# A change to a kernel

A Trainium2 kernel in raw Bass. Each change is traced through the code before it is run; then its result is given, and at the end why.

## The inputs

The reference program's inputs, by name, type and shape:

~~~text
x: float32 [8, 100, 1024]
ctx_4096: float32 [8, 361, 1024]
mask_1x1xSxS2_ff0: float32 [1, 1, 100, 361]
g_xattn: float32 [2]
g_ffn: float32 [2]
L0_xattn_Wq: float32 [1536, 1024]
L0_xattn_Wk: float32 [384, 1024]
L0_xattn_Wv: float32 [384, 1024]
L0_xattn_Wo: float32 [1024, 1536]
L0_ffn_W: float32 [1024, 1024]
L0_ffn_b: float32 [1024]
L0_ffn_Wq: float32 [256, 1024]
L0_ffn_Wk: float32 [256, 1024]
L0_ffn_A: float32 [8, 16, 1024]
L0_ffn_Bm: float32 [8, 1024, 16]
L1_xattn_Wq: float32 [4096, 1024]
L1_xattn_Wk: float32 [1024, 1024]
L1_xattn_Wv: float32 [1024, 1024]
L1_xattn_Wo: float32 [1024, 4096]
L1_xattn_q_norm_w: float32 [128]
L1_xattn_k_norm_w: float32 [128]
L1_ffn_W_res: float32 [16, 1024]
L1_ffn_W_pre: float32 [4, 1024]
L1_ffn_W_post: float32 [4, 1024]
L1_ffn_H_res_base: float32 [4, 4]
L1_ffn_H_pre_base: float32 [4]
L1_ffn_H_post_base: float32 [4]
L1_ffn_gate: float32 [1]
L1_ffn_W_branch: float32 [256, 256]
~~~

## The kernel

This version passes the check below. Parts that the changes do not touch are left out, as marked.

~~~python
from contextlib import ExitStack
import concourse.bass as bass
from concourse import mybir
F32 = mybir.dt.float32
F32R = mybir.dt.float32r
ALU = mybir.AluOpType
ACT = mybir.ActivationFunctionType
AX = mybir.AxisListType
P = 128
B, S, D = 8, 100, 1024
T = B * S
HT = T // 2
NC = D // P
KEYS = 361
KR, KC = 121, 3
# ... lines 16 to 18 left out
HG = 4
KV0, KV1 = G0 * HD0, G1 * HD1
RMS_EPS = 1e-5
BANK = 512
BANKS = 4
FIRST = 1
DMA_FIRST = 16
def allocators(nc, stack, stage):
    def sb(name, shape, dtype=F32):
        return stack.enter_context(nc.sbuf_tensor(f"{stage}_{name}", shape, dtype))
    def ps(name, shape):
        return stack.enter_context(nc.psum_tensor(f"{stage}_{name}", shape, F32))
    sems = []
    def sem(name):
        sems.append(nc.alloc_semaphore(f"{stage}_{name}"))
        return sems[-1]
# ... lines 35 to 42 left out
def project_context_layer1(nc, io, scratch):
    HALF = KV1 // 2
    NGROUP = KC * 2
    HH = HALF // HD1
    RAW = 4
    EARLY = 4
    with ExitStack() as stack:
        sb, ps, sem = allocators(nc, stack, "context1")
        w_raw = sb("w_raw", [P, RAW, KV1])
# ... lines 52 to 67 left out
        eps = sb("eps", [P, 1])
        ident = sb("ident", [P, P])
        one = sb("one", [P, 1])
        ps_rows = ps("ps_rows", [P, 4, BANK])
        ps_turn = ps("ps_turn", [P, 2, BANK])
# ... lines 73 to 78 left out
        w_lo_done = sem("w_lo_done")
# ... lines 80 to 93 left out
        turned = sem("turned")
        turn_read = sem("turn_read")
# ... lines 96 to 100 left out
        w_load = [w_load0, w_load1, w_load2, w_load3]
# ... lines 102 to 171 left out
            def batch(b, next_batch):
                act.wait_ge(turned, FIRST + b * G1)
                for n in range(NGROUP):
                    act.wait_ge(rows_done, FIRST + b * 2 * NGROUP + n + 1)
                    act.activation(k_rows[:, n // 2, (n % 2) * HALF:(n % 2 + 1) * HALF],
                                   ps_rows[:KR, n % 4], ACT.Copy).then_inc(bank_read, 1)
                for n in range(EARLY):
                    copy_v(b, n)
                    if n == 1:
                        act.wait_ge(summed, FIRST + (b + 1) * NGROUP)
                        act.activation(k_root[:], k_sum[:], ACT.Sqrt, bias=eps[:KR], scale=1.0 / HD1
                                       ).then_inc(rooted, 1)
                for g in range(G1):
                    act.wait_ge(turned, FIRST + b * G1 + g + 1)
                    act.wait_ge(kt_store[g % 2], DMA_FIRST + (b * (G1 // 2) + g // 2) * 16)
                    act.activation(kt_out[:, g % 2], ps_turn[:, g % 2, :KEYS], ACT.Copy,
                                   scale=norm_ww[:]).then_inc(turn_read, 1)
                copy_v(b, NGROUP - 2)
                if next_batch:
                    split_next_context(b, range(NC - 1))
                copy_v(b, NGROUP - 1)
                if next_batch:
                    split_next_context(b, (NC - 1,))
# ... lines 195 to 214 left out
            def batch(b):
                dve.wait_ge(rooted, FIRST + b)
                for n in range(NGROUP):
                    kc, half = n // 2, n % 2
                    part = k_rows[:, kc, half * HALF:(half + 1) * HALF]
                    dve.wait_ge(bank_read, BANKS + b * 2 * NGROUP + n + 1)
                    dve.wait_ge(summed, FIRST + b * NGROUP + n)
                    dve.tensor_tensor(k_square[:], part, part, ALU.mult).then_inc(squared, 1)
                    dve.wait_ge(squared, b * NGROUP + n + 1)
                    at = kc * G1 + half * HH
                    dve.tensor_reduce(k_sum[:, at:at + HH], k_square[:].rearrange("p (h d) -> p h d", d=HD1),
                                      AX.X, ALU.add).then_inc(summed, 1)
                dve.wait_ge(rooted, FIRST + b + 1)
                dve.reciprocal(k_scale[:], k_root[:]).then_inc(scaled, 1)
                dve.wait_ge(scaled, b + 1)
                for kc in range(KC):
                    rows = k_rows[:, kc].rearrange("p (h d) -> p h d", d=HD1)
                    dve.tensor_tensor(rows, rows, k_scale[:, kc * G1:(kc + 1) * G1].unsqueeze(2)
                                      .to_broadcast([KR, G1, HD1]), ALU.mult).then_inc(k_normed, 1)
# ... lines 234 to 282 left out
def layer_norm(nc, io, stage, tokens, ln_hi, ln_lo, load=False):
    with ExitStack() as stack:
        sb, ps, sem = allocators(nc, stack, stage)
# ... lines 286 to 290 left out
        eps = sb("eps", [P, 1])
# ... lines 292 to 342 left out
            def roots(s):
                act.wait_ge(var_done, s + 1)
                act.activation(root[:, s * HT:(s + 1) * HT], ps_var[:, s, :HT], ACT.Sqrt, bias=eps[:]
                               ).then_inc(rooted, 1)
# ... lines 347 to 377 left out
def project_layer0(nc, io, scratch, ln_hi, ln_lo):
    RING = 7
    KN = KEYS + 1
    XK, XV = 2 * G0, B
    with ExitStack() as stack:
        sb, ps, sem = allocators(nc, stack, "context0")
        w_raw = sb("w_raw", [P, 2, KV0])
# ... lines 385 to 393 left out
        ps_out = ps("ps_out", [P, RING, BANK])
        w_load = [sem("w_load0"), sem("w_load1")]
        w_hi_done = sem("w_hi_done")
        w_lo_done = sem("w_lo_done")
# ... lines 398 to 449 left out
        def _(act):
# ... lines 451 to 455 left out
            with act.Fori(0, B // 2) as i:
                for j in range(2):
# ... lines 458 to 462 left out
                    for n, is_k, k, slot in groups(j):
# ... lines 464 to 468 left out
                        else:
                            act.wait_ge(v_store[slot], DMA_FIRST + (i * KC + (j * KC + k) // 2) * 16)
                            act.activation(v_out[:, slot], ps_out[:KR, n, 0:KV0], ACT.Copy).then_inc(bank_read, 1)
            for n in range(XK + XV):
                act.wait_ge(group_done, 2 * RING + B * RING + n + 1)
                bank = n % RING
                if n < XK:
                    act.wait_ge(kt_store[n % 2], DMA_FIRST + 16 * (B * G0 // 2 + n // 2))
                    act.activation(kt_out[:, n % 2], ps_out[:HD0, bank, 0:HT], ACT.Copy).then_inc(bank_read, 1)
                else:
                    b = n - XK
                    act.wait_ge(v_store[b % 2], DMA_FIRST + 16 * (B * KC // 2 + b // 2))
                    act.activation(v_out[:S, b % 2], ps_out[:S, bank, 0:KV0], ACT.Copy).then_inc(bank_read, 1)
        @block.vector
        def _(dve):
            for i in range(NW):
                hi, lo = (wk_hi, wk_lo) if i < NC else (wv_hi, wv_lo)
                dve.wait_ge(w_hi_done, i + 1)
                dve.tensor_tensor(lo[:, i % NC], w_raw[:, i % 2], hi[:, i % NC].bitcast(F32),
                                  ALU.subtract).then_inc(w_lo_done, 1)
            with dve.Fori(0, B // 2) as i:
                for j in range(2):
                    for c in range(NC):
                        dve.wait_ge(ctx_hi_done, (2 * i + j) * NC + c + 1)
                        dve.tensor_tensor(ctx_lo[:, j, c], ctx_raw[:, c], ctx_hi[:, j, c].bitcast(F32),
                                          ALU.subtract).then_inc(ctx_lo_done, 1)
        @block.tensor
        def _(pe):
            def product(out, left, right, wait=None):
                for c in range(NC):
                    if wait:
                        wait(c)
                    for a, b in ((0, 0), (0, 1), (1, 0)):
                        mm = pe.matmul(out, left[a](c), right[b](c), start=(c == 0 and a == b == 0),
                                       stop=(c == NC - 1 and a == 1))
                mm.then_inc(group_done, 1)
            pe.sem_inc(group_done, 2 * RING)
            with pe.Fori(0, B // 2) as i:
                for j in range(2):
                    b = 2 * i + j
                    for n, is_k, k, _ in groups(j):
                        pe.wait_ge(bank_read, b * RING + n + 1)
                        def wait(c, n=n, k=k, is_k=is_k, b=b):
                            if n == 0:
                                pe.wait_ge(ctx_lo_done, b * NC + c + 1)
                            if k == 0:
                                pe.wait_ge(w_lo_done, c + 1 + (0 if is_k else NC))
                        if is_k:
                            at = slice(k * HD0, (k + 1) * HD0)
                            product(ps_out[:HD0, n, 0:KN],
                                    (lambda c: wk_hi[:, c, at], lambda c: wk_lo[:, c, at]),
                                    (lambda c: ctx_hi[:, j, c, 0:KN], lambda c: ctx_lo[:, j, c, 0:KN]), wait)
                        else:
                            at = slice(k * KR, (k + 1) * KR)
                            product(ps_out[:KR, n, 0:KV0],
                                    (lambda c: ctx_hi[:, j, c, at], lambda c: ctx_lo[:, j, c, at]),
                                    (lambda c: wv_hi[:, c], lambda c: wv_lo[:, c]), wait)
            for n in range(XK + XV):
                pe.wait_ge(bank_read, B * RING + n + 1)
                if n < XK:
                    at, tk = slice(n // 2 * HD0, (n // 2 + 1) * HD0), slice(n % 2 * HT, (n % 2 + 1) * HT)
                    product(ps_out[:HD0, n % RING, 0:HT],
                            (lambda c: wk_hi[:, c, at], lambda c: wk_lo[:, c, at]),
                            (lambda c: ln_hi[:, c, tk], lambda c: ln_lo[:, c, tk]))
                else:
                    tk = slice((n - XK) * S, (n - XK + 1) * S)
                    product(ps_out[:S, n % RING, 0:KV0],
                            (lambda c: ln_hi[:, c, tk], lambda c: ln_lo[:, c, tk]),
                            (lambda c: wv_hi[:, c], lambda c: wv_lo[:, c]))
def attend(nc, io, scratch, tokens, ln_hi, ln_lo, layer):
    G, HD = (G0, HD0) if layer == 0 else (G1, HD1)
    ROWS = [real_rows(kc) for kc in range(KC)] + ([S] if layer == 0 else [])
    NK, NCH = sum(ROWS), len(ROWS)
    wq, wo = io["wq0"] if layer == 0 else io["wq1"], io["wo0"] if layer == 0 else io["wo1"]
# ... lines 543 to 553 stand in the diff
        sb, ps, sem = allocators(nc, stack, f"attend{layer}")
# ... lines 555 to 563 stand in the diff
        pt = sb("pt", [KR, 2, NCH, HG * S])
        neg_max = sb("neg_max", [S, P_SLOTS, HG])
        exp_bias = sb("exp_bias", [S, P_SLOTS, HG])
        exp_sum = sb("exp_sum", [S, P_SLOTS, HG])
        exp_inv = sb("exp_inv", [S, P_SLOTS, HG])
        ident = sb("ident", [P, P])
        one = sb("one", [P, 1])
        gate_in = sb("gate_in", [P, 1])
        gate = sb("gate", [P, 1])
        if layer == 1:
# ... lines 574 to 584 stand in the diff
        w_load = [sem("w_load0"), sem("w_load1")]
        w_hi_done = sem("w_hi_done")
        w_lo_done = sem("w_lo_done")
# ... lines 588 to 596 stand in the diff
        inverted = sem("inverted")
        p_ready = sem("p_ready")
        turned = sem("turned")
        turn_read = [sem("turn_read_act"), sem("turn_read_dve")]
# ... lines 601 to 607 stand in the diff
        r_turned = sem("r_turned")
        r_rooted = sem("r_rooted")
        r_ready = sem("r_ready")
        consts = sem("consts")
# ... lines 612 to 657 stand in the diff
            pool.memset(ident[:], 0.0).then_inc(consts, 1)
            pool.wait_ge(consts, 1)
            pool.affine_select(out=ident[:], in_=ident[:], compare_op=ALU.not_equal, fill=1.0,
                               base=0, pattern=[[-1, P]], channel_multiplier=1).then_inc(consts, 1)
            if layer == 1:
                pool.memset(eps[:], RMS_EPS * HD).then_inc(consts, 1)
                pool.memset(head_pick[:], 0.0).then_inc(consts, 1)
                pool.wait_ge(consts, 4)
                for h in range(HG):
# ... lines 667 to 910 stand in the diff
    EXPERTS = P // DK
    QK, TILES = 2 * EC, 2 * EC + 1 + NC
    RAW, SPLIT = 2, 4
    HB = B // 2
    with ExitStack() as stack:
        sb, ps, sem = allocators(nc, stack, "ffn")
        w_raw = sb("w_raw", [P, RAW, NC, P])
        w_hi = sb("w_hi", [P, SPLIT, NC, P], F32R)
        w_lo = sb("w_lo", [P, SPLIT, NC, P], F32R)
        bm_raw = sb("bm_raw", [P, D])
        bm_hi = sb("bm_hi", [P, D], F32R)
        bm_lo = sb("bm_lo", [P, D], F32R)
        q = sb("q", [P, EC, T])
        qk = sb("qk", [P, EC, T])
        pick = sb("pick", [P, EC, E])
        neg_max = sb("neg_max", [S, B])
        shifted = sb("shifted", [S, B, E])
        weight = sb("weight", [S, B, E])
        total = sb("total", [S, B])
        inverse = sb("inverse", [S, B])
        spread = sb("spread", [S, B, E, R])
        h = sb("h", [P, T])
        wh = sb("wh", [P, T])
        wh_hi = sb("wh_hi", [P, T], F32R)
        wh_lo = sb("wh_lo", [P, T], F32R)
        ident = sb("ident", [P, P])
        one = sb("one", [P, 1])
        gate_in = sb("gate_in", [P, 1])
        gate = sb("gate", [P, 1])
        bias = sb("bias", [P, NC])
        gated_bias = sb("gated_bias", [P, NC])
        ps_big = ps("ps_big", [P, BANKS, BANK])
        ps_score = ps("ps_score", [P, BANK])
        ps_weight = ps("ps_weight", [P, 2, BANK])
        w_load = [sem("w_load0"), sem("w_load1")]
        side_load = sem("side_load")
        w_hi_done = sem("w_hi_done")
        w_lo_done = sem("w_lo_done")
# ... lines 949 to 952 left out
        biased = sem("biased")
        gemm_done = sem("gemm_done")
        q_read = sem("q_read")
        k_read = sem("k_read")
        h_read = sem("h_read")
        o_read = sem("o_read")
        scored = sem("scored")
        softmax = sem("softmax")
        exped = sem("exped")
# ... lines 962 to 966 left out
        def half(s):
            return slice(s * HT, (s + 1) * HT)
        @block.sync
        def _(sp):
            sp.dma_start(gate_in[:], io["gf"][0]).then_inc(side_load, 16)
            sp.dma_start(bias[:], io["bT"]).then_inc(side_load, 16)
            sp.dma_start(bm_raw[:], io["bmT"]).then_inc(side_load, 16)
            for t in range(TILES):
                sp.wait_ge(w_lo_done, t + 1)
                sp.dma_start(w_raw[:, t % RAW], io["wf"][t].rearrange("p (c n) -> p c n", c=NC)
                             ).then_inc(w_load[t % RAW], 16)
        @block.gpsimd
        def _(pool):
            pool.memset(ident[:], 0.0).then_inc(consts, 1)
            pool.memset(one[:], 1.0).then_inc(consts, 1)
# ... lines 982 to 1015 left out
            def split(t):
                dve.wait_ge(w_hi_done, t + 1)
                dve.tensor_tensor(w_lo[:, t % SPLIT], w_raw[:, t % RAW], w_hi[:, t % SPLIT].bitcast(F32),
                                  ALU.subtract).then_inc(w_lo_done, 1)
# ... lines 1020 to 1117 left out
def mix_streams(nc, io, tokens, out):
    N, C = 4, D // 4
    CC = C // P
    NL = N * N + 2 * N
    TAU, ITERS, EPS_LN, EPS_RMS = 0.1, 50, 1e-5, 1.1920929e-07
    HB = B // 2
    BV = 5
    QUARTER = NC // 2
    with ExitStack() as stack:
        sb, ps, sem = allocators(nc, stack, "mix")
# ... lines 1128 to 1134 left out
        ident = sb("ident", [P, P])
# ... lines 1136 to 1138 left out
        eps = sb("eps", [S, 2])
# ... lines 1140 to 1161 left out
        ps_turn = ps("ps_turn", [P, 4, BANK])
# ... lines 1163 to 1411 left out
            def normalise(turned):
                view = h[:].rearrange("p b i j -> p b j i") if turned else h[:]
                step(dve.tensor_reduce(side[:], view, AX.X, ALU.add))
                step(dve.reciprocal(side2[:], side[:]))
                step(dve.tensor_tensor(h[:], h[:], (columns if turned else rows)(side2[:]), ALU.mult))
# ... lines 1417 to 1439 left out
    scratch = {
        name: nc.dram_tensor(f"scratch_{name}", shape, F32, kind="Internal").ap()
        for name, shape in (
            ("k0", (G0, HD0, B, KEYS + S)), ("v0", (B, KR, KC, KV0)), ("v0x", (B, S, KV0)),
            ("k1", (G1, HD1, B, KEYS)), ("v1", (B, KR, KC, KV1)))
    }
    project_context_layer1(nc, io, scratch)
    with ExitStack() as stack:
        sb, _, _ = allocators(nc, stack, "stream")
        tokens = sb("tokens", [P, NC, T])
        with ExitStack() as inner:
            sb, _, _ = allocators(nc, inner, "normed")
            ln_hi = sb("hi", [P, NC, T], F32R)
            ln_lo = sb("lo", [P, NC, T], F32R)
# ... lines 1454 to 1498 left out
def kernel(**inputs):
# ... lines 1500 to 1504 left out
    for name, value in lay_out({k: np.asarray(v) for k, v in inputs.items()}).items():
        value = np.ascontiguousarray(value)
        arrays[f"in_{name}"] = value
        io[name] = nc.dram_tensor(f"in_{name}", value.shape, F32, kind="ExternalInput").ap()
# ... lines 1509 to 1512 left out
~~~

## The check

Each version is built for the chip and then run in the instruction-level simulator with its race detector on. The run must end, and the outputs must be finite and agree with the reference within bounds. A version can fail by a data race, a semaphore race, a deadlock, NaN or inf, wrong values, a read of memory that it has not written, or a refusal by the build. The simulator fills memory that was never written with NaN and refuses most reads of bytes that still belong to an earlier tile.

## Change 1, to the kernel above

~~~diff
--- before.py
+++ after.py
@@ -543,11 +543,10 @@
     k_dram = scratch["k0"] if layer == 0 else scratch["k1"]
     v_dram = scratch["v0"] if layer == 0 else scratch["v1"]
     SCALE = float(HD) ** -0.5
-    TILES = 8
+    HB = B // 2
+    NU = 2 * G * HB
+    LEAD = 7
     RAW, SPLIT = 2, 4
-    QG, OG = 8, 16
-    GEMMS = QG + OG
-    AHEAD = 2
     P_SLOTS, KV_SLOTS = 3, 4
     KV_DMAS = 3 if layer == 0 else 2
     with ExitStack() as stack:
@@ -555,9 +554,9 @@
         w_raw = sb("w_raw", [P, RAW, D])
         w_hi = sb("w_hi", [P, SPLIT, D], F32R)
         w_lo = sb("w_lo", [P, SPLIT, D], F32R)
-        q = sb("q", [HD, HG, T])
-        o_hi = sb("o_hi", [HD, HG, T], F32R)
-        o_lo = sb("o_lo", [HD, HG, T], F32R)
+        q = sb("q", [HD, 2, HG, HT])
+        o_hi = sb("o_hi", [HD, 2, HG, HT], F32R)
+        o_lo = sb("o_lo", [HD, 2, HG, HT], F32R)
         k_in = sb("k_in", [HD, KV_SLOTS, NK])
         v_in = sb("v_in", [KR, KV_SLOTS, NCH, HD])
         p = sb("p", [S, P_SLOTS, HG, NK])
@@ -574,11 +573,12 @@
             mask = sb("mask", [S, KEYS])
             q_square = sb("q_square", [HD, 2, HT])
             head_pick = sb("head_pick", [HD, HG, HG])
-            q_sum = sb("q_sum", [HG, T])
-            q_root = sb("q_root", [S, B, HG])
-            q_scale = sb("q_scale", [S, B, HG])
+            q_sum = sb("q_sum", [HG, HT])
+            q_root = sb("q_root", [S, 2, HB, HG])
+            q_scale = sb("q_scale", [S, 2, HB, HG])
             eps = sb("eps", [P, 1])
-        ps_big = ps("ps_big", [P, BANKS, BANK])
+        ps_gemm = ps("ps_gemm", [P, 2, BANK])
+        ps_score = ps("ps_score", [P, 2, BANK])
         ps_turn = ps("ps_turn", [P, 2, BANK])
         ps_out = ps("ps_out", [P, BANK])
         ps_sum = ps("ps_sum", [P, BANK])
@@ -588,9 +588,9 @@
         kv_load = [sem("kv_load0"), sem("kv_load1"), sem("kv_load2"), sem("kv_load3")]
         gemm_done = sem("gemm_done")
         q_read = sem("q_read")
+        o_read = sem("o_read")
         s_done = sem("s_done")
         s_read = sem("s_read")
-        masked = sem("masked")
         maxed = sem("maxed")
         biased = sem("biased")
         exped = sem("exped")
@@ -601,7 +601,6 @@
         pv_done = sem("pv_done")
         o_hi_done = sem("o_hi_done")
         o_lo_done = sem("o_lo_done")
-        o_read = sem("o_read")
         q_squared = sem("q_squared")
         q_summed = sem("q_summed")
         q_sum_copied = sem("q_sum_copied")
@@ -612,46 +611,74 @@
         side_load = sem("side_load")
         gated = sem("gated")
         block = stack.enter_context(nc.Block())
-        PT_USED = KV_SLOTS - 1
-        GEMM0 = 12 + FIRST
-        def tile_free(g, t):
-            return GEMM0 + g * GEMMS + 2 * (t - 3) if t >= HG else FIRST + g * GEMMS + 4 * t
-        def slot_turned(g, b):
-            return 2 * NCH + (g * B + max(b - P_SLOTS + 1, 0)) * NCH
-        def w_view(w, slot, t):
-            if t < HG:
-                return w[:, slot, 0:NC * HD].rearrange("p (c n) -> p c n", c=NC)
-            return w[:HD, slot].rearrange("p (h n) -> p h n", h=HG)
-        def w_flat(w, slot, t):
-            return w[:, slot, 0:NC * HD] if t < HG else w[:HD, slot]
+        tiles = [("q", n) for n in range(LEAD)]
+        for u in range(NU):
+            if u >= HB:
+                tiles.append(("o", u - HB))
+            if u + LEAD < NU:
+                tiles.append(("q", u + LEAD))
+        tiles += [("o", u) for u in range(NU - HB, NU)]
+        place = {tile: j for j, tile in enumerate(tiles)}
+        gemms = [(kind, n, half) for kind, n in tiles for half in range(2 if kind == "o" else 1)]
+        gemm_at = {gemm: j for j, gemm in enumerate(gemms)}
+        def where(u):
+            return u // (G * HB), u // HB % G, u % HB
+        def batch(u):
+            s, _, k = where(u)
+            return s * HB + k
+        def tokens_of(u):
+            s = where(u)[0]
+            return slice(s * HT, (s + 1) * HT)
+        reads_before = [[0, 0]]
+        for t in range(NU * NCH):
+            last = list(reads_before[-1])
+            last[t % NCH % 2] += 1
+            reads_before.append(last)
+        def w_view(w, j):
+            if tiles[j][0] == "q":
+                return w[:, j % SPLIT, 0:NC * HD].rearrange("p (c n) -> p c n", c=NC)
+            return w[:HD, j % SPLIT].rearrange("p (h n) -> p h n", h=HG)
+        def w_flat(w, slot, j):
+            return w[:, slot, 0:NC * HD] if tiles[j][0] == "q" else w[:HD, slot]
+        def step_tiles(u):
+            return [place[t] for t in (("o", u - HB), ("q", u + LEAD)) if t in place] if u < NU else \
+                [place["o", v] for v in range(NU - HB, NU)] if u == NU else []
         @block.sync
         def _(sp):
             sp.dma_start(gate_in[:], io["gx"][layer]).then_inc(side_load, 16)
             if layer == 1:
                 sp.dma_start(mask[:], io["mask"]).then_inc(side_load, 16)
-            def tile(g, t):
-                sp.wait_ge(w_lo_done, g * TILES + t + 1)
-                src = wq[g * HG + t] if t < HG else wo[g * HG + t - HG]
-                sp.dma_start(w_flat(w_raw, t % RAW, t), src).then_inc(w_load[t % RAW], 16)
-            def kv(g, b):
-                sp.wait_ge(pv_done, g * B + b + 1)
-                slot = b % KV_SLOTS
+            def tile(j):
+                kind, n = tiles[j]
+                _, g, k = where(n)
+                if j >= RAW:
+                    sp.wait_ge(w_lo_done, j - RAW + 1)
+                src = (wq if kind == "q" else wo)[g * HG + k]
+                sp.dma_start(w_flat(w_raw, j % RAW, j), src).then_inc(w_load[j % RAW], 16)
+            def kv(u):
+                if u >= NU:
+                    return
+                _, g, _ = where(u)
+                b, slot = batch(u), u % KV_SLOTS
+                if u >= KV_SLOTS:
+                    sp.wait_ge(pv_done, u - KV_SLOTS + 1)
                 done = kv_load[slot]
                 sp.dma_start(k_in[:, slot], k_dram[g][:, b, :]).then_inc(done, 16)
-                sp.dma_start(v_in[:, slot, 0:KC], v_dram[b][:, :, bass.ds(g * HD, HD)]).then_inc(done, 16)
+                sp.dma_start(v_in[:, slot, 0:KC], v_dram[b][:, :, g * HD:(g + 1) * HD]).then_inc(done, 16)
                 if layer == 0:
-                    sp.dma_start(v_in[:S, slot, KC], scratch["v0x"][b][:, bass.ds(g * HD, HD)]).then_inc(done, 16)
-            with sp.Fori(0, G) as g:
-                tile(g, 0)
-                tile(g, 1)
-                for b in range(KV_SLOTS):
-                    kv(g, b)
-                for t in range(2, 6):
-                    tile(g, t)
-                for b in range(KV_SLOTS, B):
-                    if b + 2 < TILES:
-                        tile(g, b + 2)
-                    kv(g, b)
+                    sp.dma_start(v_in[:S, slot, KC], scratch["v0x"][b][:, g * HD:(g + 1) * HD]).then_inc(done, 16)
+            for j in range(RAW):
+                tile(j)
+            for u in range(KV_SLOTS - 1):
+                kv(u)
+            for j in range(RAW, LEAD):
+                tile(j)
+            for j in step_tiles(0) + step_tiles(1):
+                tile(j)
+            for u in range(NU):
+                kv(u + KV_SLOTS - 1)
+                for j in step_tiles(u + 2):
+                    tile(j)
         CONSTS = 9 if layer == 1 else 3
         @block.gpsimd
         def _(pool):
@@ -667,244 +694,290 @@
                     pool.memset(head_pick[:, h, h:h + 1], 1.0).then_inc(consts, 1)
             pool.memset(one[:], 1.0).then_inc(consts, 1)
             pool.wait_ge(consts, CONSTS)
-            with pool.Fori(0, G) as g:
-                for t in range(TILES):
-                    pool.wait_ge(w_load[t % RAW], (g * (TILES // RAW) + t // RAW + 1) * 16)
-                    pool.wait_ge(gemm_done, tile_free(g, t))
-                    hi = w_flat(w_hi, t % SPLIT, t)
-                    pool.tensor_tensor(hi, w_flat(w_raw, t % RAW, t), one[:hi.shape[0]].to_broadcast(hi.shape), ALU.mult
-                                       ).then_inc(w_hi_done, 1)
+            for j in range(len(tiles)):
+                pool.wait_ge(w_load[j % RAW], (j // RAW + 1) * 16)
+                if j >= SPLIT:
+                    kind, n = tiles[j - SPLIT]
+                    pool.wait_ge(gemm_done, gemm_at[kind, n, 1 if kind == "o" else 0] + 1)
+                hi = w_flat(w_hi, j % SPLIT, j)
+                pool.tensor_tensor(hi, w_flat(w_raw, j % RAW, j), one[:hi.shape[0]].to_broadcast(hi.shape), ALU.mult
+                                   ).then_inc(w_hi_done, 1)
         @block.scalar
         def _(act):
             act.wait_ge(side_load, 16 * (1 + layer))
             act.activation(gate[:], gate_in[:], ACT.Tanh).then_inc(gated, 1)
             act.wait_ge(consts, CONSTS)
-            act.sem_inc(turn_read[0], 1)
-            def exps(g, b, pair):
-                act.wait_ge(biased if layer == 0 else maxed, 2 * (g * B + b) + pair + 1)
-                if layer == 0 and pair == 0:
-                    act.wait_ge(turned, slot_turned(g, b))
-                slot = b % P_SLOTS
+            def exps(u, pair):
+                if u >= NU:
+                    return
+                slot = u % P_SLOTS
+                act.wait_ge(biased if layer == 0 else maxed, 2 * u + pair + 1)
+                if layer == 0 and pair == 0 and u >= P_SLOTS:
+                    act.wait_ge(turned, (u - P_SLOTS + 1) * NCH)
                 for h in (2 * pair, 2 * pair + 1):
                     if layer == 0:
-                        act.activation(p[:, slot, h], ps_big[:S, h, :NK], ACT.Exp, bias=exp_bias[:, slot, h:h + 1],
-                                       scale=SCALE, accum_out=exp_sum[:, slot, h:h + 1]).then_inc(s_read, 1)
+                        act.activation(p[:, slot, h], ps_score[:S, h % 2, :NK], ACT.Exp, bias=exp_bias[:, slot, h:h + 1],
+                                       scale=SCALE, accum_out=exp_sum[:, slot, h:h + 1]).then_inc(exped, 1)
                     else:
                         act.activation(p[:, slot, h], p[:, slot, h], ACT.Exp, bias=neg_max[:, slot, h:h + 1],
                                        accum_out=exp_sum[:, slot, h:h + 1]).then_inc(exped, 1)
-            with act.Fori(0, G) as g:
-                act.wait_ge(s_done, FIRST + g * B * HG)
-                for n in range(QG):
-                    act.wait_ge(gemm_done, GEMM0 + g * GEMMS + n + 1)
-                    if layer == 1:
-                        if n >= 2:
-                            act.wait_ge(q_summed, g * QG + n - 1)
-                        act.activation(q_square[:, n % 2], ps_big[:HD, n % BANKS, :HT], ACT.Square).then_inc(q_squared, 1)
-                    act.activation(q[:, n // 2, n % 2 * HT:(n % 2 + 1) * HT], ps_big[:HD, n % BANKS, :HT],
-                                   ACT.Copy).then_inc(q_read, 1)
+            def copy_q(n):
+                if n >= NU:
+                    return
+                i, h = n // HB, n % HB
+                bank = gemm_at["q", n, 0] % 2
+                act.wait_ge(gemm_done, gemm_at["q", n, 0] + 1)
                 if layer == 1:
-                    for s in range(2):
-                        act.wait_ge(q_summed, g * QG + QG)
-                        act.activation(q_sum[:, s * HT:(s + 1) * HT], (ps_out, ps_sum)[s][:HG, :HT], ACT.Copy
-                                       ).then_inc(q_sum_copied, 1)
-                    act.wait_ge(r_turned, g + 1)
-                    act.activation(q_root[:], ps_sum[:S, 0:B * HG].rearrange("p (b h) -> p b h", h=HG), ACT.Sqrt,
-                                   bias=eps[:S]).then_inc(r_rooted, 1)
-                exps(g, 0, 0)
-                exps(g, 0, 1)
-                exps(g, 1, 0)
-                for b in range(B):
-                    for kc in range(NCH):
-                        i = b * NCH + kc
-                        if i % 2 == 0:
-                            act.wait_ge(turned, 2 * NCH + g * B * NCH + i + 1)
-                            act.wait_ge(pv_done, PT_USED + g * B + b)
-                            act.activation(pt[:ROWS[kc], b % 2, kc], ps_turn[:ROWS[kc], 0, :HG * S], ACT.Copy
-                                           ).then_inc(turn_read[0], 1)
-                    if b + 1 < B:
-                        exps(g, b + 1, 1)
-                    if b + AHEAD < B:
-                        exps(g, b + AHEAD, 0)
-                    act.wait_ge(pv_done, KV_SLOTS + g * B + b + 1)
-                    if b == 0:
-                        act.wait_ge(gemm_done, GEMM0 + g * GEMMS)
-                    act.activation(o_hi[:, :, b * S:(b + 1) * S], ps_out[:HD, :HG * S].rearrange("p (h t) -> p h t", h=HG),
-                                   ACT.Copy).then_inc(o_hi_done, 1)
+                    if n >= 2:
+                        act.wait_ge(q_summed, n - 1)
+                    act.activation(q_square[:, n % 2], ps_gemm[:HD, bank, :HT], ACT.Square).then_inc(q_squared, 1)
+                if i >= 2:
+                    act.wait_ge(s_done, (i - 1) * HB * HG)
+                act.activation(q[:, i % 2, h], ps_gemm[:HD, bank, :HT], ACT.Copy).then_inc(q_read, 1)
+            def copy_sums(i):
+                act.wait_ge(q_summed, (i + 1) * HG)
+                if i:
+                    act.wait_ge(r_turned, i)
+                act.activation(q_sum[:], ps_sum[:HG, :HT], ACT.Copy).then_inc(q_sum_copied, 1)
+            def roots(i):
+                act.wait_ge(r_turned, i + 1)
+                if i >= 2:
+                    act.wait_ge(r_ready, i - 1)
+                act.activation(q_root[:, i % 2], ps_sum[:S, 0:HB * HG].rearrange("p (b h) -> p b h", h=HG), ACT.Sqrt,
+                               bias=eps[:S]).then_inc(r_rooted, 1)
+            def copy_turn(u, kc):
+                act.wait_ge(turned, u * NCH + kc + 1)
+                if u >= 2:
+                    act.wait_ge(pv_done, u - 1)
+                act.activation(pt[:ROWS[kc], u % 2, kc], ps_turn[:ROWS[kc], 0, :HG * S], ACT.Copy
+                               ).then_inc(turn_read[0], 1)
+            for n in range(LEAD):
+                copy_q(n)
+                if layer == 1 and n == HG:
+                    copy_sums(0)
+                    roots(0)
+            for u in range(2):
+                exps(u, 0)
+                exps(u, 1)
+            for u in range(NU):
+                i, k = u // HB, u % HB
+                copy_turn(u, 0)
+                exps(u + 2, 0)
+                copy_turn(u, 2)
+                if layer == 1 and k == 1 and u + HB < NU:
+                    copy_sums(i + 1)
+                exps(u + 2, 1)
+                act.wait_ge(pv_done, u + 1)
+                if i >= 2 and k == 0:
+                    act.wait_ge(gemm_done, gemm_at["o", (i - 1) * HB - 1, 1] + 1)
+                act.activation(o_hi[:, i % 2, :, k * S:(k + 1) * S],
+                               ps_out[:HD, :HG * S].rearrange("p (h t) -> p h t", h=HG), ACT.Copy).then_inc(o_hi_done, 1)
+                if layer == 1 and k == 1 and u + HB < NU:
+                    roots(i + 1)
+                copy_q(u + LEAD)
         @block.vector
         def _(dve):
-            dve.sem_inc(w_lo_done, RAW)
-            dve.sem_inc(turn_read[1], 1)
-            dve.sem_inc(o_read, BANKS)
-            dve.sem_inc(o_lo_done, FIRST)
             dve.wait_ge(gated, 1)
-            def split(g, t):
-                dve.wait_ge(w_hi_done, g * TILES + t + 1)
-                dve.tensor_tensor(w_flat(w_lo, t % SPLIT, t), w_flat(w_raw, t % RAW, t),
-                                  w_flat(w_hi, t % SPLIT, t).bitcast(F32), ALU.subtract).then_inc(w_lo_done, 1)
-            def maxima(g, b):
-                slot = b % P_SLOTS
-                for pair in range(2):
-                    heads = slice(2 * pair, 2 * pair + 2)
-                    if layer == 0:
-                        dve.wait_ge(s_done, FIRST + g * B * HG + b * HG + heads.stop)
-                        dve.tensor_reduce(neg_max[:, slot, heads], ps_big[:S, heads, :NK], AX.X, ALU.max, negate=True
-                                          ).then_inc(maxed, 1)
-                        dve.wait_ge(maxed, 2 * (g * B + b) + pair + 1)
-                        dve.tensor_scalar(exp_bias[:, slot, heads], neg_max[:, slot, heads], SCALE, None, ALU.mult
-                                          ).then_inc(biased, 1)
-                        continue
-                    if pair == 0:
-                        dve.wait_ge(turned, slot_turned(g, b))
-                    for h in (2 * pair, 2 * pair + 1):
-                        dve.wait_ge(s_done, FIRST + g * B * HG + b * HG + h + 1)
-                        dve.scalar_tensor_tensor(p[:, slot, h], ps_big[:S, h, :NK], q_scale[:, b, h:h + 1], mask[:],
-                                                 ALU.mult, ALU.add).then_inc(s_read, 1)
-                    dve.wait_ge(s_read, g * B * HG + b * HG + heads.stop)
-                    dve.tensor_reduce(neg_max[:, slot, heads], p[:, slot, heads], AX.X, ALU.max, negate=True
+            def split(j):
+                dve.wait_ge(w_hi_done, j + 1)
+                dve.tensor_tensor(w_flat(w_lo, j % SPLIT, j), w_flat(w_raw, j % RAW, j),
+                                  w_flat(w_hi, j % SPLIT, j).bitcast(F32), ALU.subtract).then_inc(w_lo_done, 1)
+            def maxima(u, pair):
+                if u >= NU:
+                    return
+                i, k, slot = u // HB, u % HB, u % P_SLOTS
+                heads = slice(2 * pair, 2 * pair + 2)
+                if layer == 0:
+                    dve.wait_ge(s_done, u * HG + heads.stop)
+                    dve.tensor_reduce(neg_max[:, slot, heads], ps_score[:S, :, :NK], AX.X, ALU.max, negate=True
                                       ).then_inc(maxed, 1)
-            def normalise(g, b):
-                slot = b % P_SLOTS
-                dve.wait_ge(s_read if layer == 0 else exped, g * B * HG + (b + 1) * HG)
+                    dve.wait_ge(maxed, 2 * u + pair + 1)
+                    dve.tensor_scalar(exp_bias[:, slot, heads], neg_max[:, slot, heads], SCALE, None, ALU.mult
+                                      ).then_inc(biased, 1)
+                    return
+                if pair == 0 and u >= P_SLOTS:
+                    dve.wait_ge(turned, (u - P_SLOTS + 1) * NCH)
+                if pair == 0 and k == 0:
+                    dve.wait_ge(r_ready, i + 1)
+                for h in (2 * pair, 2 * pair + 1):
+                    dve.wait_ge(s_done, u * HG + h + 1)
+                    dve.scalar_tensor_tensor(p[:, slot, h], ps_score[:S, h % 2, :NK], q_scale[:, i % 2, k, h:h + 1], mask[:],
+                                             ALU.mult, ALU.add).then_inc(s_read, 1)
+                dve.wait_ge(s_read, u * HG + heads.stop)
+                dve.tensor_reduce(neg_max[:, slot, heads], p[:, slot, heads], AX.X, ALU.max, negate=True
+                                  ).then_inc(maxed, 1)
+            def normalise(u):
+                if u >= NU:
+                    return
+                slot = u % P_SLOTS
+                dve.wait_ge(exped, (u + 1) * HG)
                 dve.reciprocal(exp_inv[:, slot], exp_sum[:, slot]).then_inc(inverted, 1)
-                dve.wait_ge(inverted, g * B + b + 1)
+                dve.wait_ge(inverted, u + 1)
                 for h in range(HG):
                     dve.tensor_scalar(p[:, slot, h], p[:, slot, h], exp_inv[:, slot, h:h + 1], None, ALU.mult
                                       ).then_inc(p_ready, 1)
-            with dve.Fori(0, G) as g:
-                for t in range(4):
-                    split(g, t)
-                if layer == 1:
-                    dve.wait_ge(r_rooted, g + 1)
-                    dve.reciprocal(q_scale[:], q_root[:]).then_inc(r_ready, 1)
-                    dve.wait_ge(r_ready, g + 1)
-                maxima(g, 0)
-                maxima(g, 1)
-                normalise(g, 0)
-                for b in range(B):
-                    if b < 4:
-                        split(g, 4 + b)
-                    for kc in range(NCH):
-                        i = b * NCH + kc
-                        if i % 2 == 1:
-                            dve.wait_ge(turned, 2 * NCH + g * B * NCH + i + 1)
-                            dve.wait_ge(pv_done, PT_USED + g * B + b)
-                            dve.tensor_copy(pt[:ROWS[kc], b % 2, kc], ps_turn[:ROWS[kc], 1, :HG * S]
-                                            ).then_inc(turn_read[1], 1)
-                    if b + 1 < B:
-                        normalise(g, b + 1)
-                    if b + AHEAD < B:
-                        maxima(g, b + AHEAD)
-                    dve.wait_ge(o_hi_done, g * B + b + 1)
-                    at = slice(b * S, (b + 1) * S)
-                    dve.tensor_tensor(o_lo[:, :, at], ps_out[:HD, :HG * S].rearrange("p (h t) -> p h t", h=HG),
-                                      o_hi[:, :, at].bitcast(F32), ALU.subtract).then_inc(o_lo_done, 1)
-                for n in range(OG):
-                    m, at = n // 2, slice(n % 2 * HT, (n % 2 + 1) * HT)
-                    dve.wait_ge(gemm_done, GEMM0 + g * GEMMS + QG + n + 1)
-                    dve.wait_ge(o_read, g * OG + n + 1)
-                    dve.scalar_tensor_tensor(tokens[:, m, at], ps_big[:, n % BANKS, :HT], gate[:], tokens[:, m, at],
-                                             ALU.mult, ALU.add).then_inc(o_read, 1)
+            def scales(i):
+                dve.wait_ge(r_rooted, i + 1)
+                dve.reciprocal(q_scale[:, i % 2], q_root[:, i % 2]).then_inc(r_ready, 1)
+            def copy_turn(u, kc):
+                dve.wait_ge(turned, u * NCH + kc + 1)
+                if u >= 2:
+                    dve.wait_ge(pv_done, u - 1)
+                dve.tensor_copy(pt[:ROWS[kc], u % 2, kc], ps_turn[:ROWS[kc], 1, :HG * S]).then_inc(turn_read[1], 1)
+            def accumulate(u, half):
+                n = 2 * u + half
+                m, at = 2 * (u % HB) + half, tokens_of(u)
+                dve.wait_ge(gemm_done, gemm_at["o", u, half] + 1)
+                if n >= NC:
+                    dve.wait_ge(o_read, n - NC + 1)
+                dve.scalar_tensor_tensor(tokens[:, m, at], ps_gemm[:, gemm_at["o", u, half] % 2, :HT], gate[:],
+                                         tokens[:, m, at], ALU.mult, ALU.add).then_inc(o_read, 1)
+            for j in range(LEAD):
+                split(j)
+            if layer == 1:
+                scales(0)
+            for j in step_tiles(0):
+                split(j)
+            for u in range(2):
+                maxima(u, 0)
+                maxima(u, 1)
+            normalise(0)
+            for u in range(NU):
+                i, k = u // HB, u % HB
+                copy_turn(u, 1)
+                maxima(u + 2, 0)
+                if u >= HB:
+                    accumulate(u - HB, 0)
+                if NCH == 4:
+                    copy_turn(u, 3)
+                maxima(u + 2, 1)
+                if u >= HB:
+                    accumulate(u - HB, 1)
+                normalise(u + 1)
+                dve.wait_ge(o_hi_done, u + 1)
+                dve.tensor_tensor(o_lo[:, i % 2, :, k * S:(k + 1) * S],
+                                  ps_out[:HD, :HG * S].rearrange("p (h t) -> p h t", h=HG),
+                                  o_hi[:, i % 2, :, k * S:(k + 1) * S].bitcast(F32), ALU.subtract).then_inc(o_lo_done, 1)
+                if layer == 1 and k == 1 and u + HB < NU:
+                    scales(i + 1)
+                for j in step_tiles(u + 1):
+                    split(j)
+            for u in range(NU - HB, NU):
+                for half in range(2):
+                    accumulate(u, half)
         @block.tensor
         def _(pe):
-            pe.sem_inc(gemm_done, GEMM0)
-            pe.sem_inc(turned, 2 * NCH)
-            pe.sem_inc(s_done, FIRST)
-            pe.sem_inc(pv_done, KV_SLOTS)
             pe.wait_ge(consts, CONSTS)
+            def bank_free(n):
+                if n >= 2:
+                    kind, at, half = gemms[n - 2]
+                    if kind == "q":
+                        pe.wait_ge(q_read, at + 1)
+                    else:
+                        pe.wait_ge(o_read, 2 * at + half + 1)
             def product(out, chunks, left, right):
                 for c in range(chunks):
                     for a, b in ((0, 0), (0, 1), (1, 0)):
                         mm = pe.matmul(out, left[a](c), right[b](c), start=(c == 0 and a == b == 0),
                                        stop=(c == chunks - 1 and a == 1))
                 mm.then_inc(gemm_done, 1)
-            def queries(g):
-                for n in range(QG):
-                    t, tk = n // 2, slice(n % 2 * HT, (n % 2 + 1) * HT)
-                    if n % 2 == 0:
-                        pe.wait_ge(w_lo_done, RAW + g * TILES + t + 1)
-                    if n < BANKS:
-                        pe.wait_ge(o_read, g * OG + n + 1)
-                    else:
-                        pe.wait_ge(q_read, g * QG + n - BANKS + 1)
-                    hi, lo = w_view(w_hi, t % SPLIT, t), w_view(w_lo, t % SPLIT, t)
-                    product(ps_big[:HD, n % BANKS, :HT], NC, (lambda c: hi[:, c], lambda c: lo[:, c]),
-                            (lambda c: ln_hi[:, c, tk], lambda c: ln_lo[:, c, tk]))
-                    if layer == 1 and n > 0:
-                        sum_squares(g, n - 1)
-                if layer == 1:
-                    sum_squares(g, QG - 1)
-            def turn_sums():
-                for b in range(B):
+            def queries(n):
+                if n >= NU:
+                    return
+                j, at, tk = place["q", n], gemm_at["q", n, 0], tokens_of(n)
+                pe.wait_ge(w_lo_done, j + 1)
+                bank_free(at)
+                hi, lo = w_view(w_hi, j), w_view(w_lo, j)
+                product(ps_gemm[:HD, at % 2, :HT], NC, (lambda c: hi[:, c], lambda c: lo[:, c]),
+                        (lambda c: ln_hi[:, c, tk], lambda c: ln_lo[:, c, tk]))
+            def outputs(u, half):
+                j, at, i = place["o", u], gemm_at["o", u, half], u // HB
+                if half == 0:
+                    pe.wait_ge(w_lo_done, j + 1)
+                    pe.wait_ge(o_lo_done, (i + 1) * HB)
+                bank_free(at)
+                hi, lo = w_view(w_hi, j), w_view(w_lo, j)
+                col = slice(half * P, (half + 1) * P)
+                product(ps_gemm[:, at % 2, :HT], HG, (lambda h: hi[:, h, col], lambda h: lo[:, h, col]),
+                        (lambda h: o_hi[:, i % 2, h], lambda h: o_lo[:, i % 2, h]))
+            def sum_squares(n):
+                if n >= NU:
+                    return
+                i, h = n // HB, n % HB
+                pe.wait_ge(q_squared, n + 1)
+                if h == 0 and i:
+                    pe.wait_ge(r_rooted, i)
+                pe.matmul(ps_sum[:HG, :HT], head_pick[:, h], q_square[:, n % 2], start=(h == 0),
+                          stop=(h == HG - 1)).then_inc(q_summed, 1)
+            def turn_sums(i):
+                pe.wait_ge(q_sum_copied, i + 1)
+                for b in range(HB):
                     turn = pe.transpose(ps_sum[:S, b * HG:(b + 1) * HG], q_sum[:, b * S:(b + 1) * S], ident[:HG, :HG])
                 turn.then_inc(r_turned, 1)
-            def sum_squares(g, n):
-                h, s = n // 2, n % 2
-                pe.wait_ge(q_squared, g * QG + n + 1)
-                if n < 2:
-                    pe.wait_ge(o_lo_done, FIRST + g * B)
-                pe.matmul((ps_out, ps_sum)[s][:HG, :HT], head_pick[:, h], q_square[:, s], start=(h == 0),
-                          stop=(h == HG - 1)).then_inc(q_summed, 1)
-            def scores(g, b):
+            def scores(u, pair):
+                if u >= NU:
+                    return
+                i, k = u // HB, u % HB
+                if pair == 0:
+                    pe.wait_ge(kv_load[u % KV_SLOTS], (u // KV_SLOTS + 1) * 16 * KV_DMAS)
+                    if k == 0:
+                        pe.wait_ge(q_read, (i + 1) * HB)
+                for h in (2 * pair, 2 * pair + 1):
+                    n = u * HG + h
+                    if n >= 2:
+                        pe.wait_ge(exped if layer == 0 else s_read, n - 1)
+                    pe.matmul(ps_score[:S, h % 2, :NK], q[:, i % 2, h, k * S:(k + 1) * S], k_in[:, u % KV_SLOTS],
+                              start=True, stop=True).then_inc(s_done, 1)
+            def turns(u, kc):
+                at, t = sum(ROWS[:kc]), u * NCH + kc
+                before = reads_before[t][kc % 2]
+                if before:
+                    pe.wait_ge(turn_read[kc % 2], before)
                 for h in range(HG):
-                    if b == 0:
-                        pe.wait_ge(q_read, g * QG + QG)
-                    else:
-                        pe.wait_ge(s_read, g * B * HG + (b - 1) * HG + h + 1)
-                    if h == 0:
-                        pe.wait_ge(kv_load[b % KV_SLOTS], (g * (B // KV_SLOTS) + b // KV_SLOTS + 1) * 16 * KV_DMAS)
-                    if layer == 1 and b == 0 and h == HG - 1:
-                        pe.wait_ge(q_sum_copied, 2 * g + 2)
-                    pe.matmul(ps_big[:S, h, :NK], q[:, h, b * S:(b + 1) * S], k_in[:, b % KV_SLOTS],
-                              start=True, stop=True).then_inc(s_done, 1)
-            def turns(g, b):
-                at = 0
+                    if kc == 0:
+                        pe.wait_ge(p_ready, u * HG + h + 1)
+                    turn = pe.transpose(ps_turn[:ROWS[kc], kc % 2, h * S:(h + 1) * S],
+                                        p[:, u % P_SLOTS, h, at:at + ROWS[kc]], ident[:S, :S])
+                turn.then_inc(turned, 1)
+            def weigh_values(u):
+                if u:
+                    pe.wait_ge(o_lo_done, u)
                 for kc in range(NCH):
-                    i = b * NCH + kc
-                    pe.wait_ge(turn_read[i % 2], g * (B * NCH // 2) + i // 2 + 1)
-                    for h in range(HG):
-                        if kc == 0:
-                            pe.wait_ge(p_ready, g * B * HG + b * HG + h + 1)
-                        turn = pe.transpose(ps_turn[:ROWS[kc], i % 2, h * S:(h + 1) * S],
-                                            p[:, b % P_SLOTS, h, at:at + ROWS[kc]], ident[:S, :S])
-                    turn.then_inc(turned, 1)
-                    at += ROWS[kc]
-            def weigh_values(g, b):
-                pe.wait_ge(o_lo_done, FIRST + g * B + b)
-                if b == 0 and layer == 1:
-                    pe.wait_ge(q_sum_copied, 2 * g + 2)
-                for kc in range(NCH):
-                    i = b * NCH + kc
-                    pe.wait_ge(turn_read[i % 2], 1 + g * (B * NCH // 2) + i // 2 + 1)
-                    mm = pe.matmul(ps_out[:HD, :HG * S], v_in[:ROWS[kc], b % KV_SLOTS, kc], pt[:ROWS[kc], b % 2, kc],
+                    pe.wait_ge(turn_read[kc % 2], reads_before[u * NCH + kc + 1][kc % 2])
+                    mm = pe.matmul(ps_out[:HD, :HG * S], v_in[:ROWS[kc], u % KV_SLOTS, kc], pt[:ROWS[kc], u % 2, kc],
                                    start=(kc == 0), stop=(kc == NCH - 1))
                 mm.then_inc(pv_done, 1)
-            def outputs(g):
-                for n in range(OG):
-                    t, m, tk = HG + n // 4, n // 2, slice(n % 2 * HT, (n % 2 + 1) * HT)
-                    if n % 4 == 0:
-                        pe.wait_ge(w_lo_done, RAW + g * TILES + t + 1)
-                    if n == 0:
-                        pe.wait_ge(o_lo_done, FIRST + g * B + B)
-                    if n < BANKS:
-                        pe.wait_ge(s_read, g * B * HG + (B - 1) * HG + n + 1)
-                    else:
-                        pe.wait_ge(o_read, BANKS + g * OG + n - BANKS + 1)
-                    hi, lo = w_view(w_hi, t % SPLIT, t), w_view(w_lo, t % SPLIT, t)
-                    col = slice(m % 2 * P, (m % 2 + 1) * P)
-                    product(ps_big[:, n % BANKS, :HT], HG, (lambda h: hi[:, h, col], lambda h: lo[:, h, col]),
-                            (lambda h: o_hi[:, h, tk], lambda h: o_lo[:, h, tk]))
-            with pe.Fori(0, G) as g:
-                queries(g)
-                scores(g, 0)
+            for n in range(LEAD):
+                queries(n)
+                if layer == 1 and n == HG + 1:
+                    turn_sums(0)
+                if layer == 1 and n:
+                    sum_squares(n - 1)
+            for u in range(2):
+                scores(u, 0)
+                scores(u, 1)
+            for u in range(NU):
+                i, k = u // HB, u % HB
+                turns(u, 0)
+                turns(u, 1)
                 if layer == 1:
-                    turn_sums()
-                scores(g, 1)
-                for b in range(B):
-                    turns(g, b)
-                    if b + AHEAD < B:
-                        scores(g, b + AHEAD)
-                    weigh_values(g, b)
-                outputs(g)
+                    sum_squares(u + LEAD - 1)
+                scores(u + 2, 0)
+                if u >= HB:
+                    outputs(u - HB, 0)
+                turns(u, 2)
+                if NCH == 4:
+                    turns(u, 3)
+                scores(u + 2, 1)
+                if layer == 1 and k == 1 and u + HB < NU:
+                    turn_sums(i + 1)
+                if u >= HB:
+                    outputs(u - HB, 1)
+                weigh_values(u)
+                queries(u + LEAD)
+            for u in range(NU - HB, NU):
+                for half in range(2):
+                    outputs(u, half)
 def feed_forward(nc, io, tokens, ln_hi, ln_lo):
     E, DK, R = 8, 32, 16
     EC = E * DK // P
~~~

### Trace

1. The diff, in order, without judgement.
   - Constants: `HB`, `NU = 2*G*HB` and `LEAD = 7` replace the GEMM counts.
   - Buffers: `q`, `o_hi` and `o_lo` become [HD,2,HG,HT]. `q_sum` halves. `q_root` and `q_scale` gain a slot.
   - PSUM: `ps_big` (4 banks) becomes `ps_gemm` (2) and `ps_score` (2).
   - Semaphores: `masked` goes, `o_read` moves, and all initial `sem_inc` calls go.
   - New tables: `tiles`, `gemms`, `reads_before`, `step_tiles`.
   - SP, Pool, ACT, DVE and PE lose their `Fori` and are unrolled over units.

2. Space and shapes. `q` was 4*800 floats and is now 2*4*400 = 3200, the same size. The o buffers are equal too, and the other SBUF changes are small. PSUM is 2+2+2+1+1 = 8 banks, the whole of it. Each product writes 400 columns or fewer, and scores write NK = 361 or 461, within 512. No operand moves to an engine that cannot reach it: Pool touches only SBUF, and `ps_*` readers are ACT and DVE.

3. Indexing. `where(u)` gives (s, g, k), with batch s*4+k. Group i = u//4 holds one g and one token half. Query unit n loads `wq[g*HG+k]` and writes head h = k of `q[:, i%2]`. Scores slice `k*S` inside the half, which is batch s*4+k. Output unit u uses wo tile k and m = 2k+half, matching the old pairing of two m values per tile. Values map correctly.

4. Does GEMM order match issue order? Tiles are q0..q6, then q7, q8, q9, q10, then o0, q11, o1, q12. PE issues q0..q6, and in trip u `outputs(u-HB,0)`, `outputs(u-HB,1)`, `queries(u+LEAD)`. The orders agree, so `gemm_at + 1` is the exact `gemm_done` value. The tail o(NU-4)..o(NU-1) agrees too.

5. Are the `ps_gemm` banks free? GEMM n waits on the reader of n-2. o(0,0) is gemm 11 and waits `q_read` 10 (q9, ACT trip 2). o(0,1) is 12 and waits `q_read` 11 (trip 3). q11 is 13 and waits `o_read` 1, which DVE gives in trip 4 before it needs q11. o(1,1) is 15 and waits `q_read` 12, given at ACT's end of trip 4. In layer 1 the Square also reads the bank. `sum_squares` waits `q_squared` before the reusing product: q10's bank is reused at trip 4 after `sum_squares(10)`, and q11's at trip 5 after `sum_squares(11)`.

6. Weight ring. SP's tile j waits `w_lo_done` j-1, so split(j-2) is done with the raw slot. Pool's tile j waits for the last GEMM of tile j-4, covering both w_hi and w_lo. Could this cycle? Tile 11 (o0) waits q7; tile 12 (q11) waits q8. Both are split at the end of DVE trip 3, and q8 ran at PE trip 1. Tiles 15 and 16 wait o0 and q11, PE trip 4, and are split at the end of trip 5. For the last four, o(NU-1) waits o(NU-5,1), issued in PE trip NU-1, whose `bank_free` depends on earlier reads only. No cycle.

7. SP order. In trip u, `kv(u+3)` waits `pv_done` u; then `step_tiles(u+2)` waits splits finished by the end of DVE trip u. PE trip u+1 needs `kv(u+3)`, already issued. In trip NU-2, `step_tiles(NU)` supplies the last four tiles. `kv_load` counts (u//4+1)*16*KV_DMAS wait for all DMAs of a slot, and the slot's next loads wait for `pv_done`, after PE's own load wait. The multi-DMA semaphore is therefore read only at full totals, as the Trainium skill's DMA page requires.

8. Scores. Score n waits the release of n-2: count n-1 of `exped` (layer 0) or `s_read` (layer 1). In layer 0 DVE reduces both banks, then raises `biased`; ACT reads only afterwards, and PE rewrites bank 0 only after the exp of head 0. The possible collision of DVE with PE closes through `biased`. Unit 0: score 2 needs `exped` 1, from `exps(0,0)`, from `maxima(0,0)`, needing `s_done` 2. It runs.

9. The p slots. `exps(3,0)` waits `turned` NCH in layer 0; layer 1 puts the wait in `maxima`. `turned` for unit u-3 implies `p_ready`, hence `inverted` and the reads of `exp_sum`. `exp_bias` reuse at unit u waits `s_done` for u, which implies `exped` 4u-1, beyond unit u-3. `pt[u%2]` waits `pv_done` u-1.

10. Turn banks. Layer 1 has NCH = 3, so kc 0,1,2 use banks 0,1,0, and `reads_before` counts 2 and 1 per unit. At u=1, kc=0 it waits `turn_read[0]` 2, given by ACT's copies 0 and 2. Layer 0 gives 2 and 2; DVE's `copy_turn(u,3)` precedes `maxima(u+2,1)`, and PE's `turns(u,3)` precedes `scores(u+2,1)`. Consistent.

11. Layer 1 norm chain, the tightest. PE n=4: `sum_squares(3)` gives `q_summed` 4. ACT after `copy_q(4)` runs `copy_sums(0)`, then `roots(0)` waits `r_turned` 1. PE reaches `turn_sums(0)` after `queries(5)`, which needs `q_read` 4, already given. `sum_squares(4)` waits `r_rooted` 1, so ACT's ps_sum read is over. At u=1, `sum_squares(7)` closes group 1; ACT's `copy_sums(1)` waits 8 and `r_turned` 1; PE turns; `roots(1)` and `scales(1)` follow; `sum_squares(8)` at u=2 waits `r_rooted` 2. `maxima(4,0)` at u=2 waits `r_ready` 2. Later u = 4i+1 repeats this, and the guard `u + HB < NU` ends it with group 2G-1.

12. Group slots. `copy_q(8)` at the end of u=1 waits `s_done` 16, reached by `scores(3,1)` in that PE trip before `queries(8)`. `scores(4,0)` waits `q_read` 8, with q7 copied at trip 0's end. At u=8 `o_hi` slot 0 waits for o(3,1), issued at PE trip 7. `o_lo` follows `o_hi_done`. `weigh_values(u)` waits `o_lo_done` u, freeing `ps_out` from ACT and DVE. Is `q_root` reused safely? `roots(2)` waits `r_ready` 1, the reciprocal of group 0.

13. Tokens. The same m and half can recur eight accumulations later, and `o_read` n-NC+1 orders it. `q_scale` rewrites are on DVE after the `s_read` waits covering the old readers.

14. Forecast. No fault stands. The riskiest access is the shared `ps_sum` bank, written by squares and transposes and read twice by ACT. `q_sum_copied` i+1 and `r_rooted` i close it. The two-bank GEMM ring closes through `bank_free`. A pass is expected.

Verdict before the run: it passes the check (chance of passing: 88 in 100).

### Result

The version passed the check. It also gave the right result on a Trainium2 chip.

## Why change 1 passed

A near version deadlocked:

~~~text
DeadlockException: Deadlock detected!
simulate(): machine quiescent with 20 timeline(s) still parked — deadlock:
  Core 0: PE waits for ACT, ACT waits for PE.
  The program has branches, so an instruction said to be still to come may never run.
  Core 0: PE is stuck at I-14062 (Matmult, kernel.py:910): attend1_r_rooted (Sem128) is 0 and must be >= 1. ACT I-10329 (Activation, kernel.py:746) would add 1, but ACT is stuck at it; 15 more instructions would add to it.
  Core 0: ACT is stuck at I-10329 (Activation, kernel.py:746): a
~~~

From that version to this one:

~~~diff
--- before.py
+++ after.py
@@ -950,8 +950,8 @@
             for n in range(LEAD):
                 queries(n)
+                if layer == 1 and n == HG + 1:
+                    turn_sums(0)
                 if layer == 1 and n:
                     sum_squares(n - 1)
-                if layer == 1 and n == HG + 1:
-                    turn_sums(0)
             for u in range(2):
                 scores(u, 0)
~~~

The layer 1 norm chain could break most easily. `ps_sum` holds the squares of a group, then the transposes made by `turn_sums`, then the next group's squares. ACT reads it in `copy_sums` and again in `roots`.

In the PE lead loop at n = 5, the passing code issues `queries(5)`, `turn_sums(0)`, then `sum_squares(4)`. ACT's `copy_sums(0)` needs `q_summed` 4, which `sum_squares(3)` gave at n = 4. `turn_sums(0)` then raises `r_turned` to 1, `roots(0)` raises `r_rooted` to 1, and `sum_squares(4)` passes its `pe.wait_ge(r_rooted, i)` with i = 1.

The near version puts `sum_squares(4)` ahead of `turn_sums(0)`. PE then waits for `r_rooted`, which only `roots(0)` can raise, while `roots(0)` waits for an `r_turned` increment queued behind PE's own wait. The message shows this: `attend1_r_rooted` "is 0 and must be >= 1", and ACT I-10329, which would add 1, is itself stuck. ACT's own line is cut off, so `r_turned` as its awaited semaphore is likely and follows from the code.

The deciding rule comes from the code: a signal must not stand behind a wait that needs it on the same in-order queue. Later groups obey it too: at u = 1 `turn_sums(1)` is issued, and `sum_squares(8)` only at u = 2.

The trace in hindsight. The pass rests mainly on step 11, which follows `sum_squares(3)`, `copy_sums(0)`, `turn_sums(0)`, `roots(0)` and `sum_squares(4)` with the right counts. It does not ask what the opposite order of the two PE calls would do.

Step 7 is false in "waits splits finished by the end of DVE trip u". For u = NU-2, `step_tiles(NU)` holds four tiles. The last two, o(NU-2) and o(NU-1), wait for the splits of o(NU-4) and o(NU-3), made at the end of DVE trip NU-1. No later SP load is held up, so the finding stands.

The other recounted values hold. The trace left no doubt open.

To carry over. When loops are unrolled into a software pipeline and one PSUM bank alternates between two uses, check on each engine's queue that the call producing a signal is issued before the call whose wait depends on it, in the lead loop as well as in the steady trips.
